# A change to a kernel

A Trainium2 kernel in raw Bass. Each change is traced through the code before it is run; then its result is given, and at the end why.

## The inputs

From the reference program:

~~~python
kernel_name = 'mk_decoder_preln_d2_seqx_r4_0b3fae'
~~~

The reference program's inputs, by name, type and shape:

~~~text
x: float32 [4, 512, 256]
ctx_768: float32 [4, 1601, 192]
mask_BxS2_bk0: bool [4, 1601]
L0_attn_in_proj_weight: float32 [768, 256]
L0_attn_in_proj_bias: float32 [768]
L0_attn_out_proj_weight: float32 [256, 256]
L0_attn_out_proj_bias: float32 [256]
L0_xattn_W_q: float32 [256, 512]
L0_xattn_W_k: float32 [192, 512]
L0_xattn_W_v: float32 [192, 512]
L0_xattn_W_o: float32 [512, 256]
L0_xattn_b_o: float32 [256]
L0_ffn_Wr: float32 [8, 256]
L0_ffn_A: float32 [8, 64, 256]
L0_ffn_Bw: float32 [8, 256, 64]
L1_attn_in_proj_weight: float32 [768, 256]
L1_attn_in_proj_bias: float32 [768]
L1_attn_gamma: float32 [1, 1, 768]
L1_attn_linear_alpha: float32 [1, 1, 256]
L1_attn_linear_gamma: float32 [1, 1, 256]
L1_attn_out_proj_weight: float32 [256, 256]
L1_attn_out_proj_bias: float32 [256]
L1_xattn_Wq: float32 [256, 1024]
L1_xattn_Wk: float32 [192, 1024]
L1_xattn_Wv: float32 [192, 1024]
L1_xattn_Wo: float32 [1024, 256]
L1_xattn_bo: float32 [256]
L1_ffn_w_gate: float32 [8, 256]
L1_ffn_w_in: float32 [8, 1024, 256]
L1_ffn_w_out: float32 [8, 256, 1024]
~~~

## The kernel

This version passes the check below. Parts that the changes do not touch are left out, as marked.

~~~python
from contextlib import ExitStack, contextmanager
import concourse.bass as bass
from concourse import mybir
F32 = mybir.dt.float32
F32R = mybir.dt.float32r
BF16 = mybir.dt.bfloat16
U8 = mybir.dt.uint8
ALU = mybir.AluOpType
ACT = mybir.ActivationFunctionType
AX = mybir.AxisListType
P = 128
B, S, C = 4, 512, 256
NT = S // P
CK = C // P
H, D = 16, 16
# ... lines 16 to 19 left out
DH = 64
# ... lines 21 to 28 left out
SLOPES = [2.0 ** (-(i + 1) / 2) for i in range(H)]
# ... lines 30 to 37 left out
def raw(ap):
    return ap.bitcast(F32)
class Core:
    def __init__(self, nc, ctx, a, out):
# ... lines 42 to 45 left out
        def sb(name, shape, dt=F32):
            return ctx.enter_context(nc.sbuf_tensor(name, shape, dt))
# ... lines 48 to 59 left out
        self.bank = [self.banks[:, i, :] for i in range(8)]
        self.ctx_split = nc.dram_tensor("ctx_split", (B, P, 3, S2E), F32).ap()
        self.wk_split = [nc.dram_tensor(f"wk_split{l}", (h // 2, P, 4, P), F32).ap() for l, h in enumerate(HEADS)]
# ... lines 63 to 69 stand in the diff
        self.rooms += 1
        with ExitStack() as ctx:
            yield lambda name, shape, dt=F32: ctx.enter_context(self.nc.sbuf_tensor(f"{name}_{self.rooms}", shape, dt))
    @contextmanager
    def stage(self):
        nc, names = self.nc, []
        self.stages += 1
        def sem(name):
            names.append(nc.alloc_semaphore(f"{name}_{self.stages}"))
            return names[-1]
        with ExitStack() as ctx:
            yield sem, ctx
# ... lines 82 to 88 left out
    def load_attention1(self, sp):
        a = self.a
        row = lambda name: a[name].rearrange("(o n) -> o n", o=1)
        for dst, src in ((self.w1[:, :, :], a["w1_in"].rearrange("(k p) n -> p k n", p=P)),
# ... lines 93 to 97 left out
            sp.dma_start(dst, src).then_inc(self.att1_in, 16)
# ... lines 99 to 115 left out
    def norm_all(self, HTA, Hn, ahead=None, low=None):
        nc, X, bank = self.nc, self.X, self.bank
        T = B * NT
        with self.stage() as (sem, ctx):
            seen, summed, std_ready, rstd_ready, rows_ready, turned, lifted = (
                sem("na_seen"), sem("na_summed"), sem("na_std"), sem("na_rstd"), sem("na_rows"), sem("na_turned"), sem("na_lifted"))
# ... lines 122 to 127 left out
            def _(dve):
# ... lines 129 to 141 left out
                for b in range(B):
# ... lines 143 to 145 left out
                    else:
                        for k in range(CK):
                            dve.wait_ge(std_ready, 2 + CK * b + k)
                            dve.tensor_tensor(low[:, b, k, :], bank[2 * b + k][:, :], raw(HTA[:, b, k, :]), ALU.subtract).then_inc(lifted, 1)
# ... lines 150 to 173 left out
    def load_experts(self, sp):
        sp.dma_start(raw(self.WE[:, :, :, :]), self.we_split).then_inc(self.we_in, 16)
        sp.dma_start(self.wg[:, :, :], self.a["wg1T"].rearrange("(k p) e -> p k e", p=P)).then_inc(self.we_in, 16)
    def constants(self, sb):
        nc, a = self.nc, self.a
        TH = NT * H
        neg, xin = [-s for s in SLOPES], [bend(h) for h in range(H)]
        with self.room() as tmp, self.stage() as (sem, ctx):
            relq = tmp("relq", [P, S])
            relb = tmp("relb", [P, BANDS, P])
            count = tmp("count", [TH, S])
            table = tmp("table", [1, TH, 3])
# ... lines 186 to 191 stand in the diff
            KF = F1 // P
            first = [tmp(f"first{i}", [P, KF, C]) for i in range(2)]
            second = [tmp(f"second{i}", [P, KF, C]) for i in range(2)]
            parts = tmp("parts", [P, 2, 2, CK * C], F32R)
            we_in = [sem("w_in0"), sem("w_in1")]
            we_out = [sem("w_out0"), sem("w_out1")]
            ready, highs, lows = sem("w_ready"), sem("w_highs"), sem("w_lows")
            bank = self.bank
            x_in, zeroed, made, tabled, tab_in, counted, related, cleared, raised, dstep, z_out = (
                sem("x_in"), sem("zeroed"), sem("made"), sem("tabled"), sem("tab_in"), sem("counted"), sem("related"),
                sem("cleared"), sem("raised"), sem("dstep"), sem("z_out"))
            block = ctx.enter_context(nc.Block())
            @block.sync
            def _(sp):
# ... lines 206 to 210 left out
                def store_expert(e):
                    sp.wait_ge(lows, e + 1)
                    sp.dma_start(self.we_split.rearrange("p i k (e n) -> e p i k n", e=E1)[e],
                                 raw(parts[:, e % 2, :, :]).rearrange("p i (k n) -> p i k n", k=CK)).then_inc(we_out[e % 2], 16)
# ... lines 215 to 218 left out
                sp.dma_start(self.bcol[:, :], a["b0_cols"]).then_inc(x_in, 16)
                sp.dma_start(self.bias[:, 0:C], a["b0_out"].partition_broadcast(P)).then_inc(x_in, 16)
                sp.dma_start(self.bias[:, 2 * C:3 * C], a["b0_in"][2 * C:3 * C].partition_broadcast(P)).then_inc(x_in, 16)
# ... lines 222 to 234 stand in the diff
                    sp.dma_start(q_rows[8 + 3 * i:11 + 3 * i].rearrange("t h n -> (t h) n"), raw(ZQ[0:3 * H, 1 + i, :])).then_inc(z_out, 16)
                for e in range(2, E1):
                    load_expert(e)
                    store_expert(e - 2)
                store_expert(E1 - 2)
# ... lines 240 to 246 stand in the diff
                pool.iota(relq[:, :], [[-1, S]], base=(NT - 1) * P, channel_multiplier=1,
                          allow_small_or_imprecise_dtypes=True).then_inc(related, 1)
# ... lines 249 to 253 left out
                pool.memset(self.ident[:, :], 0.0).then_inc(zeroed, 1)
                pool.wait_ge(zeroed, 1)
                pool.affine_select(out=self.ident[:, :], in_=self.ident[:, :], compare_op=ALU.not_equal, fill=1.0,
                                   base=0, pattern=[[-1, P]], channel_multiplier=1).then_inc(made, 1)
                pool.memset(self.ones[:, :], 1.0).then_inc(made, 1)
                pool.memset(self.tri[:, :, :], 1.0).then_inc(zeroed, 1)
# ... lines 260 to 265 stand in the diff
                    if lim < P - 1:
                        edge = self.strip[:, h, o:o + P]
# ... lines 268 to 270 left out
            def _(act):
                act.wait_ge(cleared, 3)
# ... lines 273 to 278 left out
                for e in range(E1):
# ... lines 280 to 283 left out
                    act.activation(parts[:, e % 2, 0, :], bank[e % 4][:, :], ACT.Copy).then_inc(highs, 1)
# ... lines 285 to 296 left out
            def _(dve):
# ... lines 298 to 302 left out
                for h in range(H):
                    dve.memset(table[0:1, h:TH:H, 0:1].rearrange("o t f -> o (t f)"), neg[h]).then_inc(tabled, 1)
                    dve.memset(table[0:1, h:TH:H, 1:2].rearrange("o t f -> o (t f)"), float(xin[h])).then_inc(tabled, 1)
                for t in range(NT):
                    dve.memset(table[0:1, t * H:(t + 1) * H, 2:3].rearrange("o h f -> o (h f)"), float(t * P)).then_inc(tabled, 1)
                dve.wait_ge(tabled, 2 * H + NT)
                dve.tensor_tensor(table[:, :, 1], table[:, :, 1], table[:, :, 2], ALU.add).then_inc(tabled, 1)
# ... lines 310 to 315 stand in the diff
                w = [work[:, i, :] for i in range(3)]
                link(dve.tensor_scalar(w[0], count[:, :], start, 0.0, ALU.subtract, ALU.is_ge))
# ... lines 318 to 320 left out
                link(dve.tensor_tensor(w[2], w[2], raw(ZK[:, 2, :]), ALU.mult))
                link(dve.tensor_copy(ZK[:, 0, :], w[2]))
                link(dve.tensor_tensor(ZK[:, 1, :], w[2], raw(ZK[:, 0, :]), ALU.subtract))
# ... lines 324 to 328 left out
                link(dve.tensor_tensor(ZQ[:, 2, :], w[1], raw(ZQ[:, 1, :]), ALU.subtract))
                for e in range(E1):
                    dve.wait_ge(highs, e + 1)
                    dve.tensor_tensor(parts[:, e % 2, 1, :], bank[e % 4][:, :], raw(parts[:, e % 2, 0, :]), ALU.subtract).then_inc(lows, 1)
    def self_attention(self):
        nc, a, bank, X = self.nc, self.a, self.bank, self.X
        GH = 4
        GN = GH * NT
        NG = B * H // GH
# ... lines 338 to 346 stand in the diff
            return n // GN, n % GN // GH, GH * (n // GN) + n % GH
        def banded(n):
            _, t, h = tile_of(n)
            return S - 1 - t * P > CLAMP[h % H]
        bands = [0]
# ... lines 352 to 358 stand in the diff
            if b + 1 < B:
                jobs += {1: [("p", b + 1, 0)], 3: [("p", b + 1, 1)], 17: [("p", b + 1, 2)], 19: [("p", b + 1, 3)],
# ... lines 361 to 363 left out
            if n % GN == 6 and n >= GN:
                jobs.append(("turn", n // GN - 1, 0))
            if n % GN == 11 and n // GN + 1 < NG:
                jobs.append(("row", n // GN + 1, 0))
            return jobs
        after = [("turn", NG - 1, 0), ("a", B - 1, 0), ("a", B - 1, 1), ("o", B - 1, 0), ("o", B - 1, 1)]
# ... lines 370 to 377 stand in the diff
            HI = sb("HI", [P, 2, S], F32R)
            LO = sb("LO", [P, 2, S], F32R)
            FULL = sb("FULL", [P, 2, S])
            A = sb("A", [P, NT, C])
            AT = sb("AT", [P, CK, S])
            RAISED = sb("RAISED", [P, S])
            MT = sb("MT", [P, 2, GN])
            ROW = sb("ROW", [GN, 2, P], F32R)
            bcs = sb("bcs", [P, 4])
            whole = sb("whole", [P, 1024])
            high = sb("high", [P, 1024], F32R)
# ... lines 389 to 400 stand in the diff
                sc_ready, biased, probs, used, mx_ready, mx_done = (
                    sem("s_scores"), sem("s_biased"), sem("s_probs"), sem("s_used"), sem("s_mxready"), sem("s_mxdone"))
                job_ready, job_done, full_ready, hi_ready, lo_ready, row_in = (
                    sem("s_job"), sem("s_jobdone"), sem("s_full"), sem("s_hi"), sem("s_lo"), sem("s_rowin"))
# ... lines 405 to 436 stand in the diff
                    pool.memset(flat, 0.0).then_inc(ones_made, 1)
                    pool.wait_ge(ones_made, 1)
                    pool.memset(flat[:, :, D:D + 1], 1.0).then_inc(ones_made, 1)
# ... lines 440 to 445 stand in the diff
                        if u >= 1:
                            pool.wait_ge(split_done, 2 * u)
                        pool.dma_start(whole[0:n, 0:w], src).then_inc(split_in, 16)
# ... lines 449 to 458 left out
                        pool.tensor_tensor(low[0:n, 0:w], whole[0:n, 0:w], raw(high[0:n, 0:w]), ALU.subtract).then_inc(split_done, 1)
                        pool.wait_ge(split_done, 2 * u + 2)
                        for lo, dst in to:
                            part = raw((high, low)[lo][0:n, 0:w])
                            if len(dst.shape) == 3:
                                part = part.rearrange("p (g n) -> p g n", n=dst.shape[2])
                            pool.dma_start(dst, part).then_inc(split_out, 16)
# ... lines 466 to 468 left out
                def _(pe):
                    def job(x):
# ... lines 471 to 483 left out
                        elif kind == "row":
                            pe.wait_ge(mx_done, GN * (b + 1))
                            last = pe.matmul(JB[0:GN, 0:P], MT[:, b % 2, :], ident[:, :], start=True, stop=True)
# ... lines 487 to 498 left out
                        last.then_inc(job_ready, 1)
                    def maxima(m):
# ... lines 501 to 509 stand in the diff
                        b = g // 4
                        pe.wait_ge(probs, GH * (q + 1))
# ... lines 512 to 514 left out
                            pe.wait_ge(job_done, place[("v", b, 1)] + 1)
                        for h in range(GH):
                            last = pe.matmul(OB[h * 32:(h + 1) * 32, :], SV[:, b % 2, t, GH * (g % 4) + h, :],
# ... lines 518 to 527 stand in the diff
                    for n in range(N):
                        g, t, h = tile_of(n)
                        if n >= 3:
# ... lines 531 to 537 stand in the diff
                        if n + LEAD < N:
                            maxima(n + LEAD)
                        if n % GH == GH - 1 and n >= GH:
                            values(n // GH - 1)
                    values(N // GH - 1)
# ... lines 543 to 545 left out
                def _(act):
                    def job(x):
                        kind, b, c = x
                        i = place[x]
                        if kind == "p":
                            j, col = 4 * b + c, c % 2 * 2 + c // 2
                            act.wait_ge(job_ready, i + 1)
                            if j >= 2:
                                act.wait_ge(lo_ready, j - 1)
                                act.wait_ge(hl_out[j % 2], 32 * (j // 2))
                            act.activation(FULL[:, j % 2, :], JB[:, :], ACT.Identity, bias=bcs[:, col:col + 1],
                                           scale=D ** -0.5 if c % 2 == 0 else 1.0).then_inc(job_done, 1)
                            act.wait_ge(job_done, i + 1)
                            act.activation(HI[:, j % 2, :], FULL[:, j % 2, :], ACT.Copy).then_inc(hi_ready, 1)
                        elif kind == "row":
                            act.wait_ge(job_ready, i + 1)
                            if b >= 2:
                                act.wait_ge(row_in, 32 * (b - 1))
# ... lines 564 to 571 stand in the diff
                            act.activation(AT[:, c, :], JB[:, :], ACT.Copy).then_inc(job_done, 1)
                    def raise_outputs(g):
                        act.wait_ge(used, NT * (g + 1))
# ... lines 575 to 581 left out
                    for n in range(N):
                        g = n // GN
                        if n >= RING:
                            act.wait_ge(used, n // GH - 1)
                        if banded(n):
                            act.wait_ge(biased, bands[n + 1])
                        else:
                            act.wait_ge(sc_ready, n + 1)
                        act.activation(PR[:, n % RING, :], SB[n % 3][:, :], ACT.Exp).then_inc(probs, 1)
                        for x in at(n):
                            job(x)
                        if n % GN == 4 and g >= 1:
# ... lines 594 to 598 left out
                def _(dve):
                    def job(x):
                        kind, b, c = x
                        i = place[x]
                        if kind == "p":
                            j = 4 * b + c
                            dve.wait_ge(hi_ready, j + 1)
                            if j >= 2:
                                dve.wait_ge(hl_out[j % 2], 32 * (j // 2))
                            dve.tensor_tensor(LO[:, j % 2, :], FULL[:, j % 2, :], raw(HI[:, j % 2, :]), ALU.subtract).then_inc(lo_ready, 1)
                        elif kind == "v":
                            dve.wait_ge(job_ready, i + 1)
                            dve.wait_ge(ones_made, 2)
                            if b >= 2:
                                dve.wait_ge(used, GN * (b - 1))
                            dve.tensor_tensor(SV[:, b % 2, 2 * c:2 * c + 2, :, 0:D], JB[:, :].rearrange("p (t h d) -> p t h d", t=2, h=H),
                                              vbias.unsqueeze(1).to_broadcast([P, 2, H, D]), ALU.add).then_inc(job_done, 1)
# ... lines 616 to 620 left out
                    def maxima(m):
                        g, t, h = tile_of(m)
                        col = m % GH % 2 * 8 + m % GH // 2 * NT + t
                        out = MT[:, g % 2, col:col + 1]
                        dve.wait_ge(mx_ready, m + 1)
                        if m % GN == 0 and g >= 2:
                            dve.wait_ge(job_ready, place[("row", g - 2, 0)] + 1)
                        if h % H < BANDS:
                            dve.tensor_tensor_reduce(MB[m % 3][:, :], MB[m % 3][:, :], self.strip[:, h % H, (NT - 1 - t) * P:(NT - 1 - t) * P + S],
                                                     1.0, -BIG, ALU.subtract, ALU.max, out).then_inc(mx_done, 1)
                        else:
                            dve.tensor_reduce(out, MB[m % 3][:, :], AX.X, ALU.max).then_inc(mx_done, 1)
                    def normalise(g):
                        o = JB[:, :].rearrange("p (t h d) -> p t h d", t=NT, h=GH)
# ... lines 635 to 637 left out
                        dve.reciprocal(rec, o[:, :, :, D]).then_inc(o_step, 1)
                        dve.wait_ge(o_step, g + 1)
                        c = GH * (g % 4) * D
                        dve.tensor_tensor(A[:, :, c:c + GH * D].rearrange("p t (h d) -> p t h d", h=GH), o[:, :, :, 0:D],
                                          rec.unsqueeze(3).to_broadcast([P, NT, GH, D]), ALU.mult).then_inc(job_done, 1)
                    dve.tensor_scalar(bcs[:, 0:2], self.bcol[:, 0:2], D ** -0.5, None, ALU.mult).then_inc(scaled, 1)
# ... lines 644 to 648 left out
                    for n in range(N):
                        g, t, h = tile_of(n)
                        if banded(n):
                            o = t * P + int(CLAMP[h % H])
                            w = min(P, S - o)
                            dve.wait_ge(sc_ready, n + 1)
                            s = SB[n % 3][:, o:o + w]
                            dve.tensor_tensor(s, s, self.band[:, h % H, 0:w], ALU.subtract).then_inc(biased, 1)
# ... lines 657 to 660 left out
                        if n % GN == 7 and g >= 1:
# ... lines 662 to 665 left out
    def split_pieces(self):
        a, pieces = self.a, []
        for b in range(B):
            for k in range(2):
                src, x = a["ctxT"][b][P * k:min(CC, P * (k + 1)), :], self.ctx_split[b]
                for o, w in ((0, 800), (800, S2E - 800)):
                    to = [x[:, 0, o:o + w], x[:, 1, o:o + w]] if k == 0 else [x[0:DH, 2, o:o + w], x[DH:P, 2, o:o + w]]
                    pieces.append((src[:, o:min(o + w, S2)], o + w > S2, list(enumerate(to))))
        for l in range(2):
            for split, w in ((self.wk_split[l], a[f"xk{l}"]), (self.wv_split[l], a[f"xv{l}"])):
                pieces.append((w[0:P, :], False, [(lo, split[:, :, lo, :].rearrange("g p n -> p g n")) for lo in range(2)]))
                pieces.append((w[P:CC, :], False, [(lo, split[:, r:r + DH, 2 + lo, :].rearrange("g p n -> p g n"))
                                                   for lo in range(2) for r in (0, DH)]))
        return pieces
    def cross(self, layer):
# ... lines 681 to 683 left out
        G = B * pairs
        wk_split, wv_split = self.wk_split[layer], self.wv_split[layer]
        wq_in, wo_in = a[f"xq{layer}"], a[f"xo{layer}"]
        SB, OB, MB, JB = bank[0:3], bank[3], bank[4:6], bank[6:8]
# ... lines 688 to 719 left out
        after = [("sum", G - 1, 0), ("out", G - 1, 0), ("out", G - 1, 1)]
# ... lines 721 to 733 left out
        with self.room() as sb:
# ... lines 735 to 740 left out
            V = sb("V", [P, 4, KT, P])
            PR = sb("PR", [P, RING, S])
            ACC = sb("ACC", [P, 2, 2, S])
            OT = sb("OT", [P, S])
            RD = sb("RD", [P, S])
# ... lines 746 to 763 left out
            def load_context(sp, b):
                self.cx_loads += 1
                sp.dma_start(raw(CX[:, :, :]), self.ctx_split[b]).then_inc(self.cx_in, 16)
            def load_first(sp):
                sp.dma_start(raw(WK[:, 0, :, :]), wk_split[0]).then_inc(self.cx_in, 16)
# ... lines 769 to 773 left out
            def rows(b):
                part = PR[:, 2 * b:2 * b + 2, :].rearrange("p r n -> p (r n)") if b < 3 else ACC[:, 0, :, :].rearrange("p h n -> p (h n)")
                return part.rearrange("p (t c) -> p t c", t=NT)
            cx_base = 16 * (first_loads + 2 * (layer + 1))
            with self.stage() as (sem, ctx):
                bo_in, prep, x_based, ones_made, zeroed = sem("x_boin"), sem("x_prep"), sem("x_based"), sem("x_ones"), sem("x_zeroed")
                sc_ready, probs, used, o_step, o_done, summed, normed = (
                    sem("x_scores"), sem("x_probs"), sem("x_used"), sem("x_ostep"), sem("x_odone"), sem("x_summed"), sem("x_normed"))
                mx_ready, mx_done, m_ready, inverted = sem("x_mxready"), sem("x_mxdone"), sem("x_mready"), sem("x_inverted")
                job_ready = [sem("x_job0"), sem("x_job1")]
                job_done = [sem("x_done0"), sem("x_done1")]
                k_high, q_high, k_placed, q_placed, row_in = (
                    sem("x_khigh"), sem("x_qhigh"), sem("x_kplaced"), sem("x_qplaced"), sem("x_rowin"))
                kq_in = [sem("x_kqin0"), sem("x_kqin1")]
                wo_in_sem = [sem("x_woin0"), sem("x_woin1")]
                wv_in, rows_read = sem("x_wvin"), sem("x_rowsread")
                seen, rooted, scaled, rows_dve, rows_act, turned, lifted_dve, lifted_act = (
                    sem("x_seen"), sem("x_rooted"), sem("x_scaled"), sem("x_rowsdve"), sem("x_rowsact"), sem("x_turned"),
                    sem("x_liftdve"), sem("x_liftact"))
# ... lines 793 to 800 left out
                def _(sp):
                    def load_kq(g):
                        p = g % pairs
                        sp.dma_start(raw(WK[:, g % 2, :, :]), wk_split[p]).then_inc(kq_in[g % 2], 16)
# ... lines 805 to 808 left out
                    def load_v(q):
                        sp.dma_start(raw(WV[:, :, :]), wv_split[q % (pairs // 2)]).then_inc(wv_in, 16)
# ... lines 811 to 816 left out
                    for g in range(G):
                        par = g % 2
# ... lines 819 to 823 left out
                        if g >= 2:
                            sp.wait_ge(sc_ready, 2 * KT * (g - 1))
                        for h in range(2):
                            hd = slice(h * DH, (h + 1) * DH)
                            sp.dma_start(raw(QA[hd, par, h, :]), raw(QZ[hd, h, :])).then_inc(q_placed, 16)
                            sp.dma_start(raw(QB[0:DH, par, h, :]), raw(QZ[hd, h, :])).then_inc(q_placed, 16)
                        sp.wait_ge(k_high, NC * (g + 1))
                        for h in range(2):
                            hd = slice(h * DH, (h + 1) * DH)
                            sp.dma_start(raw(KA[0:DH, par, h, :]), raw(KH[hd, :])).then_inc(k_placed, 16)
                            sp.dma_start(raw(KA[DH:P, par, h, :]), raw(KH[hd, :])).then_inc(k_placed, 16)
# ... lines 835 to 852 left out
                        sp.dma_start(raw(QB[DH:DH + 1, par, :, :].rearrange("o h (t q) -> o (h t) q", t=NT)),
                                     raw(ROW[:, par, :])).then_inc(row_in, 16)
                @block.gpsimd
                def _(pool):
                    pool.memset(raw(KB[DH:DH + 1, :, :, :]), 1.0).then_inc(ones_made, 1)
                    pool.wait_ge(ones_made, 1)
                    pool.memset(MT[:, 8:P], 0.0).then_inc(zeroed, 1)
                    pool.wait_ge(zeroed, 1)
                    pool.memset(raw(QZ[DH:P, 0, :]), 0.0).then_inc(zeroed, 1)
                    pool.memset(raw(QZ[0:DH, 1, :]), 0.0).then_inc(zeroed, 1)
                    pool.wait_ge(bo_in, 16)
                    pool.wait_ge(zeroed, 3)
# ... lines 865 to 883 left out
                def _(pe):
                    def job(x):
                        kind, g, c = x
                        i = place[x]
                        J = JB[i % 2]
# ... lines 889 to 975 left out
                    for g in range(G):
                        par = g % 2
# ... lines 978 to 1014 left out
                def _(act):
                    def job(x):
                        kind, g, c = x
                        i, par = place[x], g % 2
                        J = JB[i % 2]
# ... lines 1020 to 1106 left out
                def _(dve):
# ... lines 1108 to 1112 left out
                    def job(x):
                        kind, g, c = x
                        i, par = place[x], g % 2
                        J = JB[i % 2]
# ... lines 1117 to 1152 left out
                    def invert(g, i):
                        if i == 0:
                            wait_job(dve, ("sum", g, 0))
                        part = RD[:, i * P:(i + 1) * P]
                        dve.reciprocal(part, part).then_inc(inverted, 1)
                    def normalise(g, i):
                        half = slice(i * S // 2, (i + 1) * S // 2)
# ... lines 1160 to 1236 left out
    def top2(self, dve, link, logits, gates, exp_in, exp_out, to_exp, from_exp, turn=1):
        rows, G = logits.shape[0], logits.shape[1]
# ... lines 1239 to 1260 left out
    def mixture0(self):
        nc, HTA, Hn, X, bank = self.nc, self.HTA, self.Hn, self.X, self.bank
        KR = E0 * R0 // P
        G = B * E0
# ... lines 1265 to 1269 left out
        with self.room() as sb, self.stage() as (sem, ctx):
# ... lines 1271 to 1297 left out
            def _(pe):
                def product(b):
                    J = bank[2 + b % 2]
# ... lines 1301 to 1308 left out
                def outputs(b):
                    pe.wait_ge(wb_done, b + 1)
                    for c in range(2):
                        i = 2 * b + c
                        J = bank[4 + i % 4]
# ... lines 1314 to 1377 left out
    def attention1(self):
# ... lines 1379 to 1385 left out
        with self.room() as sb, self.stage() as (sem, ctx):
            QK = sb("QK", [P, B, NT, 2 * C])
            V = sb("V", [P, B, NT, C])
            prod = sb("prod", [P, 2, NT, C])
            A = sb("A", [P, 2, NT, C])
# ... lines 1391 to 1393 left out
            y_ready, y_done, step, to_exp, from_exp, weighed, a_ready, turned, lifted, o_ready, o_done = (
                sem("t_y"), sem("t_ydone"), sem("t_step"), sem("t_toexp"), sem("t_fromexp"), sem("t_weighed"),
                sem("t_a"), sem("t_turned"), sem("t_lifted"), sem("t_o"), sem("t_odone"))
# ... lines 1397 to 1400 left out
            def _(pe):
                def rows(J, b, t, o, n):
# ... lines 1403 to 1417 left out
                def output(b):
# ... lines 1419 to 1423 left out
                    src = V[:, 0, :, :] if b == 0 else A[:, b % 2, :, :]
# ... lines 1425 to 1446 left out
            def _(act):
                def copy(x):
# ... lines 1449 to 1451 left out
                    if kind == "qk":
                        to = QK[:, b, i, :]
                    elif kind == "k":
                        to = QK[:, b, 2 * i:2 * i + 2, C:2 * C]
                    else:
                        to = V[:, b, 2 * i:2 * i + 2, :]
                    src = bank[n % 4][:, :]
                    act.activation(to, src if kind == "qk" else src.rearrange("p (t n) -> p t n", t=2), ACT.Copy).then_inc(y_done, 1)
                def weights(b):
                    act.wait_ge(to_exp, b)
                    act.activation(sc[:, :, 0:b + 1], sc[:, :, 0:b + 1], ACT.Exp, scale=D ** -0.5).then_inc(from_exp, 1)
# ... lines 1463 to 1481 left out
            def _(dve):
# ... lines 1483 to 1496 left out
                for b in range(1, B):
# ... lines 1498 to 1502 left out
                    for s in range(b + 1):
                        link(dve.tensor_tensor(prod[:, s % 2, :, :], QK[:, b, :, 0:C], QK[:, s, :, C:2 * C], ALU.mult))
                        done(dve.tensor_reduce(sc[:, :, s:s + 1].rearrange("p r o -> p (r o)"),
                                               flat(prod[:, s % 2, :, :]).rearrange("p (r d) -> p r d", d=D), AX.X, ALU.add))
# ... lines 1507 to 1520 left out
                    for s in range(b + 1):
                        dst = out if s == 0 else prod[:, s % 2, :, :]
                        link(dve.tensor_tensor(heads_of(dst), heads_of(V[:, s, :, :]),
                                               sc[:, :, s].rearrange("p (t h) -> p t h", t=NT).unsqueeze(3).to_broadcast([P, NT, H, D]),
# ... lines 1525 to 1533 left out
    def mixture1(self):
        nc, X, bank, WE = self.nc, self.X, self.bank, self.WE
        HT = (self.HH, self.HL)
        G = NT * E1
        N = B * NT * E1 // 2
        PB = N // B
# ... lines 1540 to 1543 left out
        with self.stage() as (sem, ctx):
            split, lg_ready, to_exp, from_exp, step, y_ready, y_done = (
                sem("g_split"), sem("g_lg"), sem("g_toexp"), sem("g_fromexp"), sem("g_step"), sem("g_y"), sem("g_ydone"))
            block = ctx.enter_context(nc.Block())
            @block.sync
            def _(sp):
                for b in range(B):
                    sp.wait_ge(y_done, 2 * PB * (b + 1))
# ... lines 1552 to 1554 left out
            def _(pe):
                def logits(b):
                    if b >= 2:
                        pe.wait_ge(to_exp, b - 1)
                    for t in range(NT):
                        for n, (k, u, v) in enumerate((k, u, v) for k in range(CK) for u in range(2) for v in range(2)):
# ... lines 1561 to 1566 left out
                for n in range(N):
                    b, e2, t = n // PB, n % PB // NT, n % NT
                    if n % PB == 4 and b + 1 < B:
# ... lines 1570 to 1572 left out
                    parts = [(k, u, v) for k in range(CK) for u, v in ((0, 0), (0, 1), (1, 0))]
                    for i, (k, u, v) in enumerate(parts):
                        last = pe.matmul(YB[n % 6][:, :], HT[u][:, b, k, t * P:(t + 1) * P], WE[:, v, k, 2 * C * e2:2 * C * (e2 + 1)],
                                         start=(i == 0), stop=(i == len(parts) - 1))
# ... lines 1577 to 1585 left out
            def _(dve):
# ... lines 1587 to 1596 left out
                dve.tensor_tensor(self.wgs[:, 1, :, :], self.wg[:, :, :], raw(self.wgs[:, 0, :, :]), ALU.subtract).then_inc(split, 1)
                for b in range(B):
                    gate(b)
                    for j in range(PB // 2):
                        n = PB * b + 2 * j
                        e2 = n % PB // NT
# ... lines 1603 to 1614 left out
    def run(self):
        with self.room() as sb:
            self.strip = sb("strip", [P, BANDS, (2 * NT - 1) * P], BF16)
            self.band = sb("band", [P, BANDS, P])
# ... lines 1619 to 1624 stand in the diff
        with self.room() as sb:
            self.middle_room(sb)
            self.norm_all(self.HTA, self.Hn, self.load_middle)
# ... lines 1628 to 1664 left out
def kernel(**inputs):
# ... lines 1666 to 1669 left out
    aps = {k: nc.dram_tensor(f"in_{k}", v.shape, mybir.dt.from_np(v.dtype), kind="ExternalInput").ap()
           for k, v in arrays.items()}
    out = nc.dram_tensor("out_x", (B, S, C), F32, kind="ExternalOutput").ap()
# ... lines 1673 to 1676 left out
~~~

## The check

Each version is built for the chip and then run in the instruction-level simulator with its race detector on. The run must end, and the outputs must be finite and agree with the reference within bounds. A version can fail by a data race, a semaphore race, a deadlock, NaN or inf, wrong values, a read of memory that it has not written, or a refusal by the build. The simulator fills memory that was never written with NaN and refuses most reads of bytes that still belong to an earlier tile. The race detector takes semaphore waits and drains, with what follows from them, as order. Queue order serves between TensorE's matmuls and transposes, except in the row-tile case below; on another engine it does not order a compute instruction's write after an earlier compute instruction's read, whatever the distance. It also counts as data races, when nothing orders them, two engines on one PSUM bank and 32-partition quadrant, reads included; two matmuls from different row tiles of one tiling mode into one bank and quadrant; and two Pool instructions in which different Q7 cores both read or both write the same 16 partitions, the cores being counted from each operand's start partition. A wait on an engine's compute instruction covers its earlier compute instructions. Most reads of SBUF or PSUM bytes last written under another tensor's name are refused, padding included.

## Change 1, to the kernel above

~~~diff
--- before.py
+++ after.py
@@ -63,7 +63,7 @@
         self.wv_split = [nc.dram_tensor(f"wv_split{l}", (h // 4, P, 4, 2 * P), F32).ap() for l, h in enumerate(HEADS)]
         self.we_split = nc.dram_tensor("we_split", (P, 2, CK, E1 * C), F32).ap()
         self.k_rows = nc.dram_tensor("k_rows", (15, H, S), F32).ap()
-        self.q_rows = nc.dram_tensor("q_rows", (14, H, S), F32).ap()
+        self.q_rows = nc.dram_tensor("q_rows", (15, H, S), F32).ap()
         self.parts = nc.dram_tensor("parts", (2, 2, 4, P, S), F32).ap()
     @contextmanager
     def room(self):
@@ -186,6 +186,7 @@
             tab = tmp("tab", [TH, 3])
             m8 = tmp("m8", [P, 1])
             one = tmp("one", [H, S])
+            nil = tmp("nil", [H, S])
             work = tmp("work", [TH, 3, S])
             ZK = tmp("ZK", [TH, 3, S], F32R)
             ZQ = tmp("ZQ", [TH, 3, S], F32R)
@@ -222,13 +223,14 @@
                 sp.dma_start(self.wout[:, :, :], a["w0_out"].rearrange("(k p) n -> p k n", p=P)).then_inc(x_in, 16)
                 sp.wait_ge(tabled, 2 * H + NT + 1)
                 sp.dma_start(tab[:, :], table[:, :, :]).then_inc(tab_in, 16)
-                sp.wait_ge(cleared, 3)
+                sp.wait_ge(cleared, 4)
                 sp.wait_ge(dstep, 7)
                 k_rows, q_rows = self.k_rows, self.q_rows
                 for i in range(2):
                     sp.dma_start(k_rows[NT * i:NT * (i + 1)].rearrange("t h n -> (t h) n"), raw(ZK[:, i, :])).then_inc(z_out, 16)
                     sp.dma_start(k_rows[8 + 3 * i:11 + 3 * i].rearrange("t h n -> (t h) n"), raw(ZK[0:3 * H, 2, :])).then_inc(z_out, 16)
                 sp.dma_start(k_rows[14], one[:, :]).then_inc(z_out, 16)
+                sp.dma_start(q_rows[14], nil[:, :]).then_inc(z_out, 16)
                 sp.wait_ge(dstep, 13)
                 for i in range(2):
                     sp.dma_start(q_rows[NT * i:NT * (i + 1)].rearrange("t h n -> (t h) n"), raw(ZQ[:, 0, :])).then_inc(z_out, 16)
@@ -240,7 +242,7 @@
                 store_expert(E1 - 1)
                 for i in range(2):
                     sp.wait_ge(we_out[i], 16 * E1 // 2)
-                sp.wait_ge(z_out, 16 * 9)
+                sp.wait_ge(z_out, 16 * 10)
                 sp.wait_ge(x_in, 16 * 6)
             @block.gpsimd
             def _(pool):
@@ -260,6 +262,8 @@
                 pool.wait_ge(zeroed, 2)
                 pool.affine_select(out=self.tri[:, :, :], in_=self.tri[:, :, :], compare_op=ALU.is_gt, fill=0.0,
                                    base=0, pattern=[[1, E1], [-1, E1]], channel_multiplier=0).then_inc(made, 1)
+                pool.memset(raw(self.QS[:, :, :]), 0.0).then_inc(zeroed, 1)
+                pool.memset(raw(self.KS[:, :, :, :]), 0.0).then_inc(zeroed, 1)
                 for h in range(BANDS):
                     lim, o = (bend(h) - 1) % P, strip_start(h)
                     pool.wait_ge(raised, h + 1)
@@ -310,6 +314,7 @@
                 dve.memset(self.strip[:, :, :], 0.0).then_inc(cleared, 1)
                 dve.memset(m8[:, :], -8.0).then_inc(cleared, 1)
                 dve.memset(one[:, :], 1.0).then_inc(cleared, 1)
+                dve.memset(nil[:, :], 0.0).then_inc(cleared, 1)
                 dve.wait_ge(counted, 1)
                 dve.wait_ge(tab_in, 16)
                 slope, edge, start = tab[:, 0:1], tab[:, 1:2], tab[:, 2:3]
@@ -338,9 +343,9 @@
         N = NG * GN
         PB = H * NT
         LEAD, RING = 22, 8
-        ROWS = 63
+        MAXROW = 62
         SB, MB, OB, JB = bank[0:3], bank[3:6], bank[6], bank[7]
-        HALF = 12 * 16
+        HALF, QUART = 6 * 16, 8 * 16
         ident = self.ident
         vbias = self.bias[:, 2 * C:3 * C].rearrange("p (h d) -> p h d", h=H)
         def tile_of(n):
@@ -352,7 +357,7 @@
         for n in range(N):
             bands.append(bands[-1] + banded(n))
         def before():
-            return [("p", 0, i) for i in range(4)] + [("v", 0, 0), ("v", 0, 1)]
+            return [("p", 0, 0), ("p", 0, 1), ("v", 0, 0), ("v", 0, 1), ("p", 0, 2), ("p", 0, 3)]
         def at(n):
             b, l = n // PB, n % PB
             jobs = []
@@ -370,8 +375,7 @@
         order = before() + [("row", 0, 0)] + [x for n in range(N) for x in at(n)] + after
         place = {x: i for i, x in enumerate(order)}
         with self.room() as sb:
-            KS = sb("KS", [P, 2, H // 2, S], F32R)
-            QS = sb("QS", [P, 2, H // 2, S], F32R)
+            KS, QS = self.KS, self.QS
             HTA = sb("HTA", [P, B, CK, S])
             PR = sb("PR", [P, RING, S])
             SV = sb("SV", [P, 2, NT, H, 32])
@@ -389,12 +393,13 @@
             low = sb("low", [P, 1024], F32R)
             rec = self.small[:, 0:GN].rearrange("p (t h) -> p t h", t=NT)
             def load_rows(sp):
-                for buf in range(2):
-                    for par in range(2):
-                        k = self.k_rows.rearrange("r (i two) n -> two r i n", two=2)[par]
-                        q = self.q_rows.rearrange("r (i two) n -> two r i n", two=2)[par]
+                for par in range(2):
+                    k = self.k_rows.rearrange("r (i two) n -> two r i n", two=2)[par]
+                    for buf in range(2):
                         sp.dma_start(raw(KS[DH * par + 48:DH * par + 63, buf, :, :]), k).then_inc(self.self_in, 16)
-                        sp.dma_start(raw(QS[DH * par + 48:DH * par + 62, buf, :, :]), q).then_inc(self.self_in, 16)
+                    for gi in range(H // GH):
+                        q = self.q_rows[0:14, GH * gi:GH * gi + GH, :].rearrange("r (i two) n -> two r i n", two=2)[par]
+                        sp.dma_start(raw(QS[DH * par + 48:DH * par + 62, GH * gi + 2 * par:GH * gi + 2 * par + 2, :]), q).then_inc(self.self_in, 16)
             self.norm_all(HTA, PR[:, :, :].rearrange("p r n -> p (r n)").rearrange("p (t c) -> p t c", t=B * NT), load_rows)
             with self.stage() as (sem, ctx):
                 scaled, ones_made, x_based = sem("s_scaled"), sem("s_ones"), sem("s_based")
@@ -405,32 +410,55 @@
                 o_raised, o_step = sem("s_raised"), sem("s_ostep")
                 hl_out = [sem("s_hlout0"), sem("s_hlout1")]
                 stacked = [sem("s_stacked0"), sem("s_stacked1")]
+                q_stacked = [sem(f"s_qstacked{i}") for i in range(H // GH)]
                 padded, split_in, split_done, split_out = sem("s_padded"), sem("s_splitin"), sem("s_splitdone"), sem("s_splitout")
                 block = ctx.enter_context(nc.Block())
-                def operand(t, h, rows):
-                    return t[DH * (h % 2):DH * (h % 2) + rows, h // H % 2, h % H // 2, :]
+                def keys(h):
+                    return KS[:, h // H % 2, h % H // 2, :]
+                def queries(h):
+                    return QS[:, h % H // GH * GH + 2 * (h % 2) + h % GH // 2, :]
                 @block.sync
                 def _(sp):
+                    def part_of(b, side, half, part):
+                        return self.parts[b % 2, part, 2 * side + half].rearrange("(i two d) n -> two d i n", two=2, d=D)
+                    def store_half(b, half):
+                        if b >= 2:
+                            sp.wait_ge(stacked[half], HALF * (b - 1))
+                            for gi in range(2 * half, 2 * half + 2):
+                                sp.wait_ge(q_stacked[gi], QUART * (b - 1))
+                        for side in range(2):
+                            i, c = 4 * b + 2 * half + side, 2 * side + half
+                            sp.wait_ge(lo_ready, i + 1)
+                            sp.dma_start(self.parts[b % 2, 0, c], raw(HI[:, i % 2, :])).then_inc(hl_out[i % 2], 16)
+                            sp.dma_start(self.parts[b % 2, 1, c], raw(LO[:, i % 2, :])).then_inc(hl_out[i % 2], 16)
+                    def stack_keys(b, half):
+                        sp.wait_ge(hl_out[1], 32 * (2 * b + half + 1))
+                        if b >= 2:
+                            sp.wait_ge(sc_ready, PB * (b - 1))
+                        for blk, part in enumerate((0, 0, 1)):
+                            for par in range(2):
+                                o = DH * par + D * blk
+                                sp.dma_start(raw(KS[o:o + D, b % 2, 4 * half:4 * half + 4, :]), part_of(b, 1, half, part)[par]).then_inc(stacked[half], 16)
+                    def stack_queries(b, gi):
+                        half, i, g = gi // 2, gi % 2 * 2, 4 * b + gi
+                        sp.wait_ge(hl_out[0], 32 * (2 * b + half + 1))
+                        if b >= 1:
+                            sp.wait_ge(sc_ready, GN * (g - 3))
+                        for par in range(2):
+                            j = GH * gi + 2 * par
+                            for blk, part in enumerate((0, 1, 0)):
+                                o = DH * par + D * blk
+                                sp.dma_start(raw(QS[o:o + D, j:j + 2, :]), part_of(b, 0, half, part)[par, :, i:i + 2, :]).then_inc(q_stacked[gi], 16)
+                            o = DH * par + MAXROW
+                            sp.dma_start(raw(QS[o:o + 1, j:j + 2, :]), self.q_rows[14:15, 0:2, :]).then_inc(q_stacked[gi], 16)
                     for b in range(B):
-                        for half in range(2):
-                            for side in range(2):
-                                i = 4 * b + 2 * half + side
-                                c = 2 * side + half
-                                sp.wait_ge(lo_ready, i + 1)
-                                if b >= 2:
-                                    sp.wait_ge(stacked[half], HALF * (b - 1))
-                                sp.dma_start(self.parts[b % 2, 0, c], raw(HI[:, i % 2, :])).then_inc(hl_out[i % 2], 16)
-                                sp.dma_start(self.parts[b % 2, 1, c], raw(LO[:, i % 2, :])).then_inc(hl_out[i % 2], 16)
-                            for side in range(2):
-                                sp.wait_ge(hl_out[side], 32 * (2 * b + half + 1))
-                            if b >= 2:
-                                sp.wait_ge(sc_ready, PB * (b - 1))
-                            for side, to, parts in ((1, KS, (0, 0, 1)), (0, QS, (0, 1, 0))):
-                                for blk, part in enumerate(parts):
-                                    src = self.parts[b % 2, part, 2 * side + half].rearrange("(i two d) n -> two d i n", two=2, d=D)
-                                    for par in range(2):
-                                        o = DH * par + D * blk
-                                        sp.dma_start(raw(to[o:o + D, b % 2, 4 * half:4 * half + 4, :]), src[par]).then_inc(stacked[half], 16)
+                        store_half(b, 0)
+                        stack_keys(b, 0)
+                        stack_queries(b, 0)
+                        store_half(b, 1)
+                        stack_keys(b, 1)
+                        for gi in range(1, 4):
+                            stack_queries(b, gi)
                 @block.gpsimd
                 def _(pool):
                     flat = SV[:, :, :, :, :].rearrange("p b t h d -> p (b t h) d")
@@ -440,6 +468,7 @@
                     for t in range(B * NT):
                         pool.tensor_tensor(X[:, t, :], X[:, t, :], self.bias[:, 0:C], ALU.add).then_inc(x_based, 1)
                     pieces = self.split_pieces()
+                    pool.wait_ge(row_in, 32)
                     stores = pads = 0
                     for u, (src, pad, to) in enumerate(pieces):
                         n, w = src.shape[0], src.shape[1]
@@ -501,9 +530,11 @@
                         g, t, h = tile_of(m)
                         if m % (2 * GN) == 0:
                             pe.wait_ge(stacked[g % 4 // 2], HALF * (h // H + 1))
+                        if m % GN == 0:
+                            pe.wait_ge(q_stacked[g % 4], QUART * (g // 4 + 1))
                         if m >= 3:
                             pe.wait_ge(mx_done, m - 2)
-                        pe.matmul(MB[m % 3][:, :], operand(QS, h, ROWS - 1)[:, t * P:(t + 1) * P], operand(KS, h, ROWS - 1),
+                        pe.matmul(MB[m % 3][:, :], queries(h)[:, t * P:(t + 1) * P], keys(h),
                                   start=True, stop=True).then_inc(mx_ready, 1)
                     def values(q):
                         g, t = q // NT, q % NT
@@ -518,10 +549,10 @@
                                              PR[:, (GH * q + h) % RING, :], start=(t == 0), stop=(t == NT - 1),
                                              tile_position=(0, h * 32))
                         last.then_inc(used, 1)
-                    pe.wait_ge(self.self_in, 16 * 8)
-                    pe.wait_ge(ones_made, 2)
                     for x in before():
                         job(x)
+                    pe.wait_ge(self.self_in, 16 * 12)
+                    pe.wait_ge(ones_made, 2)
                     for m in range(LEAD):
                         maxima(m)
                     job(("row", 0, 0))
@@ -531,7 +562,7 @@
                             pe.wait_ge(probs, n - 2)
                         if n % GN == 0:
                             pe.wait_ge(row_in, 32 * (g + 1))
-                        pe.matmul(SB[n % 3][:, :], operand(KS, h, ROWS)[:, t * P:(t + 1) * P], operand(QS, h, ROWS),
+                        pe.matmul(SB[n % 3][:, :], keys(h)[:, t * P:(t + 1) * P], queries(h),
                                   start=True, stop=True).then_inc(sc_ready, 1)
                         for x in at(n):
                             job(x)
@@ -564,8 +595,8 @@
                             act.activation(ROW[:, b % 2, :], JB[0:GN, 0:P], ACT.Copy, scale=-1.0).then_inc(job_done, 1)
                             act.wait_ge(job_done, i + 1)
                             for par in range(2):
-                                o, j = DH * par + ROWS - 1, 2 * (b % 4)
-                                act.dma_start(raw(QS[o:o + 1, b // 4 % 2, j:j + 2, :].rearrange("o i (t q) -> o (i t) q", t=NT)),
+                                o, j = DH * par + MAXROW, GH * (b % 4) + 2 * par
+                                act.dma_start(raw(QS[o:o + 1, j:j + 2, :].rearrange("o i (t q) -> o (i t) q", t=NT)),
                                               raw(ROW[8 * par:8 * par + 8, b % 2, :])).then_inc(row_in, 16)
                         elif kind == "a":
                             act.wait_ge(job_ready, i + 1)
@@ -1619,6 +1650,8 @@
             self.w = sb("w", [P, CK, 3 * C])
             self.wout = sb("wout", [P, CK, C])
             self.bcol = sb("bcol", [P, 4])
+            self.KS = sb("KS", [P, 2, H // 2, S], F32R)
+            self.QS = sb("QS", [P, H, S], F32R)
             self.constants(sb)
             self.self_attention()
         self.cross(0)
~~~

### Trace

1. The diff in order.
 - `q_rows` grows to 15 rows.
 - `nil` [16, 512] is new, with its memset (`cleared` 4), its store to `q_rows[14]`, and `z_out` 16*10.
 - Pool gains memsets of QS and KS (`zeroed`).
 - `ROWS` becomes `MAXROW = 62`; `HALF` = 96, `QUART` = 128; `before()` is reordered.
 - KS and QS move to the outer room. QS becomes [P, 16, S], single-buffered.
 - `load_rows` is reshaped, with `self_in` 16*12.
 - `keys`/`queries` replace `operand`. The SP stacking is rewritten with four `q_stacked` semaphores.
 - Pool waits `row_in` 32 before the splits.
 - PE waits are added and moved. The ACT row DMA is retargeted.

2. Constants counts. DVE increments `cleared` for strip, m8, one and nil, which makes 4, and SP waits 4. ACT still waits 3, which covers strip, m8 and one; DVE alone increments it. `z_out` has 2*2 k stores, one, nil and 2*2 q stores: 10, matching 16*10. `nil` is written on all 16 partitions before its DMA. The counts agree.

3. The Pool memsets come after `pool.wait_ge(zeroed, 2)`, and no later wait on `zeroed` is printed. KS and QS are untouched by anything else in `constants`. Could `load_rows` overtake these memsets? It runs in `norm_all`, a later stage with its own block. The block's end, together with the SP program there, separates them; the exit body of `stage` is left out. Pool may write SBUF, and `raw` gives fp32.

4. Space. KS and QS are 32,768 B per partition each, as before, so the self-attention sum is unchanged. In `constants`, 64 KiB plus 2 KiB for nil are new beside the temporaries. Printed temporaries: relq 2, count 2, table 0.75, one 2, work 6, ZK 6, ZQ 6, parts 8 KiB, plus relb and four `first`/`second` tiles. F1 and BANDS are not printed, so the total cannot be formed. The self-attention room holds HTA 16, PR 16, SV 16, HI/LO/FULL 12, A and AT 8, RAISED 2 and split buffers 12; with KS/QS 64 KiB from the outer room, about 146 KiB. `constants` stays below that for moderate F1.

5. Layout. For head h = 4gi+2i+par, `queries` gives slot 4gi+2par+i. `stack_queries` writes slots j = 4gi+2par to j+1 from `part_of(...)[par, :, i:i+2, :]` with i = gi%2*2, shape [16, 2, 512] on both sides. Head 13: gi 3, par 1, i 0, slot 14; the source half is 1 at index 2, which is head 8+4+1 = 13. The row DMA uses the same j with ROW rows 8*par+4i+t, matching `col`. All three agree.

6. What does the full 128-row contraction read? KS partitions hold 0..47 stacked, 48..62 loaded and 63 zero, and likewise from 64. In QS the head's half holds 0..47, 48..61 and 62, with 63 zero from the memset; the other half is never written after the memset, so it is zero. The opposite parity of KS is finite: each `stacked[half]` batch writes both parities. Every byte has a writer under its own name.

7. Maxima formerly stopped before row 62, and now K's row 62 is 1. Is QS row 62 zero then? `stack_queries` copies `q_rows[14:15, 0:2, :]`, which is nil, into `o = DH*par+MAXROW`, and it is counted: 2*(3+1)*16 = 128 = QUART. PE waits `q_stacked[g%4]` at 128*(g//4+1) whenever m%16 == 0. Row g is written only after PE's `mx_done` 16*(g+1), then `job_ready`, so the negated maxima arrive after all maxima of g have been read. Zero in maxima, filled in scores.

8. QS is single-buffered, so can a stack hit live data? `stack_queries(b, gi)` waits `sc_ready` 16*(g-3), through group g-4. For g=4 that is 16 and for g=15 it is 192. The earlier maxima of g-4 precede on PE. The old row-62 DMA was waited through `row_in` before those scores, so write against write is ordered too. No unordered pair remains.

9. KS: `stack_keys` for b>=2 waits 64*(b-1), all scores of batch b-2 in that buffer. Batch 1 uses fresh buffer 1. `stacked[half]` receives 3*2*16 = 96 per batch = HALF. The parts reuse in `store_half(b)` waits HALF*(b-1) and QUART*(b-1) on both query groups of that half, so all readers of batch b-2 are covered.

10. Deadlock? Maxima of g start at n = 16g-22, whereas the stack needs scores only through 16g-49. For g=4: maxima at n=42, stack at `sc_ready` 16. SP's next `store_half(b+1, 0)` follows `stack_queries(b, 3)`, which waits 64b. ACT's p(b+1, 2), at n=64b+17, needs `hl_out[0]` 32*(2b+3) from that store; PE passes 64b without it. p(b+1, 0) needs only `store_half(b, 1)`, which sits behind a wait of 64b-48. The last, `stack_queries(3, 3)`, needs 192, while its maxima start at n=218. Every wait moves.

11. The start: p0, p1, v0, v1, p2, p3. SP stores half 0 after `lo_ready` 1 and 2, and ACT's p2 waits `lo_ready` 1 and `hl_out[0]` 32; both come without p2. The v jobs need `ones_made` 2 from Pool's first memsets. PE's moved waits stand before the first maxima, and values come later. Indices follow `place`; the loops driving ACT and DVE over `before()` are partly left out.

12. Semaphore mixing. `stack_queries(b, 1)` waits `hl_out[0]` 32*(2b+1) with half 1's stores in flight, but SP already saw that value in `stack_queries(b, 0)`. The Trainium skill's DMA page warns that two in-flight DMAs sharing a semaphore can fill each other's count. For `q_stacked[gi]`, batch b+1 issues after `sc_ready` 64b+16+16gi, after PE passed its wait at n = 64b+16gi-22. For `stacked[1]`, the wait is at n=64b+10 and the next increments follow p(b+1, 3) at 64b+19. Each wait is met by one set.

13. Pool's `row_in` 32: row 0 needs nothing from the splits, so no cycle. Row 1 is issued after PE passed `row_in` 32 for n=0, so 32 means both row-0 DMAs. `self_in`: 4 k and 8 q loads = 12. They cover partitions 48..62 and 48..61, disjoint from the stacks' 0..47 and 62.

14. PSUM: SB, MB, OB and JB banks keep their waits. Scores and maxima now span all rows from partition 0, and `values` uses column tiles at row 0, so no row-tile pair shares a bank. Operand shapes are 128x128 and 128x512.

15. Weighing: the riskiest new access is the single-buffered QS overwrite, closed by `sp.wait_ge(sc_ready, GN * (g - 3))`. The space in `constants` with unseen F1 and the unseen waits leave some doubt. No fault was found, so the forecast is a pass.

Verdict before the run: it passes the check (chance of passing: 86 in 100).

### Result

The version passed the check. It also gave the right result on a Trainium2 chip.

## Why change 1 passed

A near version failed with a semaphore race:

~~~text
SemaphoreRace: SP (I-679) increments semaphore 128:s_qstacked0_3 from 128 to 144 and is not ordered after PE (I-1222)'s wait for it >= 128, which can be met by SP (I-651) (incremented it to 64), SP (I-652) (incremented it to 80), SP (I-653) (incremented it to 96), SP (I-654) (incremented it to 112), SP (I-655) (incremented it to 128) and also by SP (I-652) (incremented it to 80), SP (I-653) (incremented it to 96), SP (I-654) (incremented it to 112), SP (I-655) (incremented it to 128) and this update: on hardware the wait may pass after either.
~~~

From that version to this one:

~~~diff
--- before.py
+++ after.py
@@ -411,5 +411,5 @@
                 hl_out = [sem("s_hlout0"), sem("s_hlout1")]
                 stacked = [sem("s_stacked0"), sem("s_stacked1")]
-                q_stacked = [sem("s_qstacked0"), sem("s_qstacked1")]
+                q_stacked = [sem(f"s_qstacked{i}") for i in range(H // GH)]
                 padded, split_in, split_done, split_out = sem("s_padded"), sem("s_splitin"), sem("s_splitdone"), sem("s_splitout")
                 block = ctx.enter_context(nc.Block())
@@ -425,6 +425,6 @@
                         if b >= 2:
                             sp.wait_ge(stacked[half], HALF * (b - 1))
-                            for odd in range(2):
-                                sp.wait_ge(q_stacked[odd], QUART * (2 * (b - 2) + half + 1))
+                            for gi in range(2 * half, 2 * half + 2):
+                                sp.wait_ge(q_stacked[gi], QUART * (b - 1))
                         for side in range(2):
                             i, c = 4 * b + 2 * half + side, 2 * side + half
@@ -449,7 +449,7 @@
                             for blk, part in enumerate((0, 1, 0)):
                                 o = DH * par + D * blk
-                                sp.dma_start(raw(QS[o:o + D, j:j + 2, :]), part_of(b, 0, half, part)[par, :, i:i + 2, :]).then_inc(q_stacked[g % 2], 16)
+                                sp.dma_start(raw(QS[o:o + D, j:j + 2, :]), part_of(b, 0, half, part)[par, :, i:i + 2, :]).then_inc(q_stacked[gi], 16)
                             o = DH * par + MAXROW
-                            sp.dma_start(raw(QS[o:o + 1, j:j + 2, :]), self.q_rows[14:15, 0:2, :]).then_inc(q_stacked[g % 2], 16)
+                            sp.dma_start(raw(QS[o:o + 1, j:j + 2, :]), self.q_rows[14:15, 0:2, :]).then_inc(q_stacked[gi], 16)
                     for b in range(B):
                         store_half(b, 0)
@@ -532,5 +532,5 @@
                             pe.wait_ge(stacked[g % 4 // 2], HALF * (h // H + 1))
                         if m % GN == 0:
-                            pe.wait_ge(q_stacked[g % 2], QUART * (g // 2 + 1))
+                            pe.wait_ge(q_stacked[g % 4], QUART * (g // 4 + 1))
                         if m >= 3:
                             pe.wait_ge(mx_done, m - 2)
~~~

The easiest break was in `q_stacked`. Each `stack_queries(b, gi)` issues 2*(3+1) = 8 DMAs, 128 increments, and PE waits for that multiple before a group's first maxima.

The near version used `q_stacked[g % 2]`. At b = 0 the guard `if b >= 1: sp.wait_ge(sc_ready, GN * (g - 3))` is skipped. Group 2 could therefore raise the same semaphore while PE might not yet have passed its wait for group 0, and before the increments which that wait counts had all arrived. The message shows this: SP I-679 takes `s_qstacked0_3` from 128 to 144, unordered after PE I-1222's wait for 128. I-679 is likely the first DMA of group 2.

The passing line is `q_stacked = [sem(f"s_qstacked{i}") for i in range(H // GH)]`, with `.then_inc(q_stacked[gi], 16)` and `pe.wait_ge(q_stacked[g % 4], QUART * (g // 4 + 1))`. The second set on `q_stacked[0]` belongs to group 4 and follows `sc_ready` 16. PE issued its wait for group 0 before its first score, so every increment of that set is ordered after it.

The rule comes from the message, and the Trainium skill's DMA page supports it: two DMAs in flight on one semaphore can fill each other's count.

The trace in hindsight. Step 12 decided it: it separates consecutive sets on each `q_stacked[gi]` by `sc_ready` 64b+16+16gi against PE's wait at n = 64b+16gi-22, and both numbers recount. Step 12 recounts `stacked[1]` but gives no figures for `stacked[0]`. That one holds too: the wait is at n = 64b-22, and the next increments follow p(b+1, 1) at n = 64b+3.

Step 4's "stays below that for moderate F1" was a guess, and steps 3 and 11 leaned on left-out lines. The pass settles the space doubt, the stage boundary after the Pool memsets, and the reordered start-up.

To carry over. When DMA groups issued ahead share completion semaphores by index, check for every reuse, including the first batch where a guard such as `if b >= 1` skips the wait, that the next set's first increment is ordered after the consumer's wait for the previous set or after the increments which that wait counts.
